# A change to a kernel

A Trainium2 kernel in raw Bass. Each change is traced through the code before it is run; then its result is given, and at the end why.

## The inputs

From the reference program:

~~~python
kernel_name = 'mk_gnn_resnorm_d2_gnn_r8_3acd85'
~~~

The reference program's inputs, by name, type and shape:

~~~text
x: float32 [12500, 32]
src: int32 [400000]
dst: int32 [400000]
edge_attr_32: float32 [400000, 32]
L0_gnn_W1: float32 [32, 32]
L0_gnn_att_s1: float32 [2, 16]
L0_gnn_att_d1: float32 [2, 16]
L0_gnn_b1: float32 [32]
L0_gnn_ea1: float32 [1]
L0_gnn_W2: float32 [32, 32]
L0_gnn_att_s2: float32 [2, 16]
L0_gnn_att_d2: float32 [2, 16]
L0_gnn_b2: float32 [32]
L0_gnn_W3: float32 [32, 32]
L0_gnn_att_s3: float32 [1, 32]
L0_gnn_att_d3: float32 [1, 32]
L0_gnn_b3: float32 [32]
L1_gnn_W1: float32 [96, 64]
L1_gnn_b1: float32 [64]
L1_gnn_W2: float32 [64, 32]
L1_gnn_b2: float32 [32]
~~~

## The kernel

This version passes the check below. Parts that the changes do not touch are left out, as marked.

~~~python
import concourse.bass as bass
from concourse import mybir
from contextlib import ExitStack
N_NODES, N_EDGES, F = 12500, 400000, 32
HID = 64
P = 128
NT = 98
NP = P * NT
NQ = 4
L = 512
SQ = 32
W = L // SQ
NB = 4
NI = 196 // NB
NC = 196
# ... lines 16 to 18 left out
TAILS = (352, 320)
NF = NC - len(TAILS)
FULL = NF * NQ * L
assert EP == N_EDGES and NF * L + sum(TAILS) == Q and all(0 < c <= L and c % SQ == 0 for c in TAILS)
ROW = F + 2
OW = F + 4
BIG = float(2 ** 126)
TU = 7
NU = NT // TU
TN = 14
NN = NT // TN
LEAD = L
SAMPLES = NT * 8
BLK = 7
NBLK = NT // BLK
KT = -(-(P * NBLK + SAMPLES) // P)
SLOTS = 14
assert LEAD == L
# ... lines 37 to 42 stand in the diff
def need(eng, sem, value):
    if isinstance(value, int) and value <= 0:
        return
    eng.wait_ge(sem, value)
def build(nc, I, out):
    fp32, bf16, i32 = mybir.dt.float32, mybir.dt.bfloat16, mybir.dt.int32
    ALU, ACT, AX = mybir.AluOpType, mybir.ActivationFunctionType, mybir.AxisListType
    ctx = ExitStack()
    with ctx:
# ... lines 52 to 54 left out
        def sb(name, shape, dt=fp32):
            return ctx.enter_context(nc.sbuf_tensor(name, shape, dt))
        def sem(name):
            return ctx.enter_context(nc.semaphore(name))
        def view(t, offset, dims, parts=P, p0=0):
            row = 1
            for n in t.shape[1:]:
                row *= n
            return bass.AP(tensor=t, offset=offset + p0 * row, ap=[[row, parts]] + dims)
        dstp = I["dst"]
        rrow = dram("rrow", (NC * NQ * L, 1), bf16)
        table = dram("table", (NP, F), fp32)
# ... lines 67 to 71 left out
        state = dram("state", (EP, OW), fp32)
        vmax = dram("vmax", (EP, F), fp32)
        ident = sb("ident", [P, P])
        qsel = sb("qsel", [P, P], bf16)
        nid = sb("nid", [P, NT])
        x_nm = sb("x_nm", [P, NT, F])
        x1_nm = sb("x1_nm", [P, NT, F])
        idx_all = sb("idx_all", [P, NC + NB, W], i32)
        start_nm = sb("start_nm", [P, NT])
        end_nm = sb("end_nm", [P, NT])
        has_nm = sb("has_nm", [P, NT])
        hasb_nm = sb("hasb_nm", [P, NT])
        cross_nm = sb("cross_nm", [P, NT, 3])
        last_nm = sb("last_nm", [P, NT], i32)
        scat_nm = sb("scat_nm", [P, NT], i32)
        tmp_a = sb("tmp_a", [P, NT])
        tmp_b = sb("tmp_b", [P, NT])
        tmp_c = sb("tmp_c", [P, NT])
        tmp_d = sb("tmp_d", [P, NT])
        past = sb("past", [P, NT])
# ... lines 92 to 110 left out
        nodebuf = sb("nodebuf", [P, 2 * TU * L])
        rowbuf = nodebuf[:, :].bitcast(i32).rearrange("p (t l) -> p t l", l=L)
        riota = view(nodebuf, 12 * L, [[1, SAMPLES]])
# ... lines 114 to 119 left out
        miota = sb("miota", [P, P])
# ... lines 121 to 125 left out
        rowidx = sb("rowidx", [P, KT], i32)
        bound = sb("bound", [P, KT, BLK])
        below = sb("below", [P, KT, BLK])
        is_i = sb("is_i", [P, KT, NBLK])
        nid_half = sb("nid_half", [P, NT])
# ... lines 131 to 136 stand in the diff
        r_sb = [sb(f"r_sb{b}", [P, L]) for b in range(2)]
        adf = [sb(f"adf{b}", [P, L]) for b in range(2)]
        u_sb = sb("u_sb", [P, L])
        pc = sb("pc", [P, L])
        mb = [sb(f"mb{b}", [P, L + 1]) for b in range(2)]
        s_b = [sb(f"s_b{b}", [P, L]) for b in range(2)]
        d_b = [sb(f"d_b{b}", [P, L]) for b in range(2)]
        dm_t = sb("dm_t", [P, 2, W, SQ])
        o_sb = [sb(f"o_sb{b}", [P, W, OW]) for b in range(2)]
        gx = g
        xd_in = [sb(f"xd_in{b}", [P, W, HID]) for b in range(2)]
# ... lines 148 to 151 left out
        ends = sb("ends", [P, 3, OW])
# ... lines 153 to 163 left out
        td = sb("td", [P, NT, 2])
        THX0 = NT * OW
        Z0 = THX0 + 2 * TN * HID
        Z1, Z2 = Z0 + TN * F, Z0 + 2 * TN * F
        assert Z2 + TN * F <= 2 * TU * L
        ng = view(nodebuf, 0, [[OW, NT], [1, OW]])
        thx = [view(nodebuf, THX0 + b * TN * HID, [[HID, TN], [1, HID]]) for b in range(2)]
# ... lines 171 to 176 stand in the diff
        sel_p = [view((xd_in + [dm_t])[t // 8], t % 8 * P, [[1, P]]) for t in range(KT)]
        sel_v = [(pc, h_sb[0], h_sb[1], r_sb[0], r_sb[1])[t // 5] for t in range(KT)]
        tdx = g + xd_in + [view(dm_t, 0, [[HID, W], [1, HID]])]
        bank = [ctx.enter_context(nc.psum_tensor(f"bank{k}", [P, 512], fp32)) for k in range(6)]
        xw = ctx.enter_context(nc.psum_tensor("xw", [P, 2, 512], fp32))
        p_r, p_ad, p_as = bank[0:2], bank[2], bank[3]
# ... lines 183 to 188 stand in the diff
            "xload", "x_t", "par0", "wrep", "wnode", "tickp", "samples", "sums", "ticks", "tickt", "aidx",
            "l1", "rowi", "bound", "cntv", "sel", "acc", "start", "wpe", "ticks2", "tickl")}
        q_row = [sem(f"q_row{k}") for k in range(KT)]
        E = {n: sem("e_" + n) for n in (
# ... lines 193 to 198 stand in the diff
            "ends", "dif", "exp", "zmin", "zexp", "var", "std", "xn", "pt", "xt", "pn",
            "tb", "tst0", "tst1", "chain", "headw", "out")}
        n_g = [sem(f"n_g{u}") for u in range(NU)]
        n_s = [sem(f"n_s{u}") for u in range(NN)]
        def tick(eng, which):
            eng.sem_inc(S[which], 1)
        block = ctx.enter_context(nc.Block())
        def chunk_rows(rows, v):
            if type(v) is int and v >= NF:
                return rows[NQ * first(v):NQ * first(v + 1), :].rearrange("(p j) w -> p (j w)", p=P)
            t = rows[0:FULL, :].rearrange("(v p j) w -> v p (j w)", p=P, j=W)
            return t[v, :, :] if isinstance(v, int) else t[bass.ds(v, 1), :, :].rearrange("v p k -> (v p) k")
        def cols(v, k=None):
            v = v if k is None else v * NB + k
            return TAILS[v - NF] if type(v) is int and v >= NF else L
        def before(v, k=None):
            v = v if k is None else v * NB + k
            return cols(v - 1) if type(v) is int and v > NF else L
        def chunk_tile(t, v, w):
            row = 1
            for n in t.shape[1:]:
                row *= n
            return bass.AP(tensor=t, offset=0, ap=[[row, P], [1, cols(v) // SQ * w]])
        def quarters(rows, v):
            if type(v) is int and v >= NF:
                return rows[NQ * first(v):NQ * first(v + 1), :].rearrange("(q l) w -> q (l w)", q=NQ)
            t = rows[0:FULL, :].rearrange("(v q l) w -> v q (l w)", q=NQ, l=L)
            return t[v, :, :] if isinstance(v, int) else t[bass.ds(v, 1), :, :].rearrange("v q k -> (v q) k")
# ... lines 227 to 230 left out
        def _(eng):
# ... lines 232 to 262 left out
            def later_inputs():
                for k in range(8):
                    at = (k // 2) * Q + (k % 2) * HALF * L
                    eng.dma_start(dt_[:, k, :], bass.AP(tensor=dstp.tensor, offset=LEAD + at - 1, ap=[[L, HALF], [1, L + 1]]))\
# ... lines 267 to 286 left out
                eng.dma_start(x_nm[:, :, :].rearrange("p t f -> p (t f)"), I["x"].rearrange("(p t) f -> p (t f)", t=NT)).then_inc(S["xload"], 16)
            def quarters_r(v):
                t = rrow.rearrange("(v q l) w -> v q (l w)", q=NQ, l=L)
                return t[v, :, 0:cols(v)] if isinstance(v, int) else t[bass.ds(v, 1), :, :].rearrange("v q k -> (v q) k")
            def load_r(v, b, s):
                eng.dma_start(r_in[b][:, 0:cols(v)], quarters_r(v)).then_inc(s, 16)
            def load_gat(layer, v, b):
                n = layer * NC + v
                need(eng, E["pad"], n - 1)
                tick(eng, "tickl")
                eng.dma_start(ad[b][:, 0:cols(v), :].rearrange("q e h -> q (e h)"), quarters(aux, v)).then_inc(E[f"ld{b}"], 16)
# ... lines 298 to 300 left out
            def node(step):
                n0 = step * NN
                if step:
                    if step < 4:
                        src = bass.AP(tensor=state.tensor, offset=(NQ * first(NC - 1) + TAILS[-1] - 1) * OW, ap=[[0, P], [TAILS[-1] * OW, 3], [1, OW]])
                        for b in range(2):
                            eng.wait_ge(E[f"st{b}"], done_st(step - 1))
                        eng.dma_start(ends[:, :, :], src).then_inc(D["ends"], 16)
                    else:
                        src = bass.AP(tensor=vmax.tensor, offset=(NQ * first(NC - 1) + TAILS[-1] - 1) * F, ap=[[0, P], [TAILS[-1] * F, 3], [1, F]])
                        for b in range(2):
                            eng.wait_ge(M[f"st{b}"], done_st(0))
                        eng.dma_start(ends[:, :, 0:F], src).then_inc(D["ends"], 16)
                if step == 4:
                    return
                w, w_d, h_tab, d_tab, h_src = (F, 2, table, adtable, th) if step < 3 else (HID, HID, tablex, adx, thx)
                for u in range(NN):
                    need(eng, D["tb"], n0 + u + 1)
                    tick(eng, "tickl")
                    d_src = td[:, u * TN:(u + 1) * TN, :] if step < 3 else tdx[u][:, 0:TN, :]
                    for t, k, src in ((d_tab, w_d, d_src), (h_tab, w, h_src[u % 2][:, :, :])):
                        tv = t.rearrange("(p t) c -> p (t c)", t=NT)
                        eng.dma_start(tv[:, u * k * TN:(u + 1) * k * TN], src.rearrange("p t c -> p (t c)")).then_inc(D[f"tst{u % 2}"], 16)
                if step == 0:
# ... lines 325 to 327 left out
                    for k in range(8):
                        at = (k % 2) * HALF * NQ * L + (k // 2) * L
                        n = min(HALF, NF - (k % 2) * HALF)
                        eng.dma_start(bass.AP(tensor=rrow.tensor, offset=at, ap=[[NQ * L, n], [1, L]]), rbf[0:n, k, :]).then_inc(S["rw"], 16)
                    for v, at, f, l, n in pieces:
                        eng.dma_start(bass.AP(tensor=rrow.tensor, offset=v * NQ * L + at, ap=[[NQ * L, 1], [L, NQ], [1, n]]),
                                      view(rbf, L + l, [[2 * L, NQ], [1, n]], parts=1, p0=f - HALF)).then_inc(S["rw"], 16)
                for u in range(NN):
                    eng.wait_ge(n_s[u], (step + 1) * TN * 16)
                for b in range(2):
                    eng.wait_ge(D[f"tst{b}"], TST[b][step + 1])
# ... lines 339 to 344 stand in the diff
                if layer == 0:
                    eng.wait_ge(S["rw"], 1 + 16 * (8 + len(pieces)))
                load_gat(layer, 0, 0)
                load_gat(layer, 1, 1)
                def steps(v, b):
                    if not isinstance(v, int) or v + 2 < NC:
                        load_gat(layer, v + 2, b)
                def fill_x(i):
                    if layer == 0:
                        w, total = 2112, EL * HID // P
                        assert total // w == NC // 2 - 1
                        eng.dma_start(wide_v[:, i * w:min(total, (i + 1) * w)] if isinstance(i, int) else wide_v[:, bass.ds(i * w, w)],
                                      wide[:, 0:min(w, total - i * w) if isinstance(i, int) else w]).then_inc(S["wide"], 16)
# ... lines 358 to 362 left out
                with eng.Fori(1, NC // 2 - 2) as i:
# ... lines 364 to 367 left out
            def load_mlp(v, b):
                need(eng, M["pre"], v * 2 - 2)
                tick(eng, "tickl")
# ... lines 371 to 373 left out
                eng.dma_start(xe_t[b][:, :], e_[v, :, :] if isinstance(v, int) else e_[bass.ds(v, 1), :, :].rearrange("v p l -> (v p) l"))\
# ... lines 375 to 379 left out
            with eng.Fori(1, NI - 1) as i:
# ... lines 381 to 386 left out
            for u in range(NU):
                eng.wait_ge(D["xn"], 3 * NN + u + 1)
                a, c = u * TU, (u + 1) * TU
                rows_out = out[0:(P - 1) * NT, :].rearrange("(p t) f -> p (t f)", t=NT)
# ... lines 391 to 394 left out
                if a < c:
                    eng.dma_start(out[(P - 1) * NT + a:(P - 1) * NT + c, :].rearrange("(p t) f -> p (t f)", p=1),
# ... lines 397 to 405 left out
        def _(eng):
            eng.memset(ident[:, :], 0.0).then_inc(S["blk"], 1)
            for o, pattern, base, mult in ((riota, [[BLK, SAMPLES]], 0, 0), (kid_last[:, :], [[BLK * P, KT]], BLK - 1, BLK),
                                           (blk_odd[:, :], [[2 * BLK, NBLK]], -1, 2 * BLK * NBLK), (j_half[:, :], [[1, BLK]], 0, 0),
                                           (kid[:, :], [[P, KT]], 0, 1), (miota[:, :], [[1, P]], 0, 0), (nid[:, :], [[1, NT]], 0, NT)):
                last = eng.iota(o, pattern=pattern, base=base, channel_multiplier=mult, allow_small_or_imprecise_dtypes=True)
            last.then_inc(S["const"], 1)
# ... lines 413 to 418 left out
            eng.affine_select(out=ident[:, :], in_=ident[:, :], compare_op=ALU.not_equal, fill=1.0,
# ... lines 420 to 434 left out
            def search():
                for t in range(KT):
                    eng.wait_ge(S["rowi"], t + 1)
                    eng.indirect_dma_start(row_ids[t], None, dst_rows,
                                           bass.IndirectOffsetOnAxis(ap=rowidx[:, t:t + 1], axis=0)).then_inc(q_row[t], 16)
            def gather_nodes(step):
                src, w = (state, OW) if step < 4 else (vmax, F)
                for t in range(NT):
                    eng.indirect_dma_start(ng[:, t, 0:w], None, src[:, :],
                                           bass.IndirectOffsetOnAxis(ap=last_nm[:, t:t + 1], axis=0)).then_inc(n_g[t // TU], 16)
            def scatter_nodes(step):
                for u in range(NN):
                    need(eng, D["tb"], step * NN + u + 1)
                    for t in range(TN):
                        at = u * TN + t
                        o, i_ = (aux, td[:, at, :]) if step < 3 else (auxx, tdx[u][:, t, :])
                        eng.indirect_dma_start(o[:, :], bass.IndirectOffsetOnAxis(ap=scat_nm[:, at:at + 1], axis=0),
# ... lines 452 to 471 left out
            def gather_edges(pass_, n, k, count=W):
                if pass_ == 3:
                    eng.wait_ge(n_s[k], 4 * TN * 16)
                need(eng, S["aidx"], n + 1)
                tick(eng, "tickp")
                for j in range(count):
                    o, t = (g[k][:, j // 2, (j % 2) * F:(j % 2 + 1) * F], table) if pass_ < 3 else (gx[k][:, j, :], tablex)
# ... lines 479 to 489 stand in the diff
            for k in range(NB):
                gather_edges(0, k, k)
            for layer in range(3):
                node(layer)
                gather_pass(layer)
            node(3)
            gather_pass(3)
# ... lines 497 to 502 stand in the diff
        def _(eng):
            eng.wait_ge(S["blk"], 7)
            def products(l):
                eng.matmul(bank[2 + l][:, 0:ROW], w_rep[l][:, :, :].rearrange("o a k -> o (a k)"), w_att[l][:, :],
# ... lines 507 to 510 left out
            for u in range(NN):
# ... lines 512 to 514 left out
                for k in range(4):
                    w = min(4, TN - 4 * k)
                    last = eng.matmul(p_n[u % 2 * 2 + k // 2][:, (k % 2) * 4 * ROW:((k % 2) * 4 + w) * ROW], x_t[u][0:w * F, k, :],
                                      w_node[0][0:w * F, 0:w, :].rearrange("p t c -> p (t c)"), start=True, stop=True)
                last.then_inc(D["pn"], 1)
            for t in range(KT):
                eng.wait_ge(S["sel"], t + 1)
                last = eng.matmul(p_start, sel_p[t], view(sel_v[t], t % 5 * NT, [[1, NT]]), start=(t == 0), stop=(t == KT - 1))
            last.then_inc(S["acc"], 1)
            eng.wait_ge(S["start"], 1)
            eng.matmul(p_next, ident[:, 1:P], start_nm[:, 0:2], start=True, stop=True).then_inc(S["acc"], 1)
# ... lines 526 to 529 left out
            def node(step):
                for u in range(NN):
# ... lines 532 to 535 left out
                    for k in range(4):
                        w = min(4, TN - 4 * k)
                        last = eng.transpose(p_t[0:w * F, k * P:(k + 1) * P],
                                             xn[b][:, 4 * k:4 * k + w, :].rearrange("p t f -> p (t f)"), ident[:, :])
                    last.then_inc(D["pt"], 1)
                    need(eng, D["xt"], m + 1)
                    need(eng, D["tb"], n)
                    for k in range(4):
# ... lines 544 to 548 left out
                            o, r = p_n[k][:, 0:w * 2 * HID], w_x[0:w * F, 0:w, :, :].rearrange("p t k c -> p (t k c)")
                        last = eng.matmul(o, xt[0:w * F, k, :], r, start=True, stop=True)
                    last.then_inc(D["pn"], 1)
            def restart_row(b, c):
                return eng.matmul(p_r[b][:, 0:c], qsel[0:NQ, :], r_in[b][:, 0:c], start=True, stop=True)
# ... lines 554 to 560 stand in the diff
                    need(eng, E["mn"], n - 1)
# ... lines 562 to 567 stand in the diff
                    last.then_inc(E["pad"], 1)
                def source(i, k):
                    v, b = i * NB + k, k % 2
                    n = v + layer * NC
                    need(eng, E["tin"], n + 1)
                    need(eng, E["u"], n)
                    c = cols(i, k)
                    eng.matmul(p_as[:, 0:c], w_as[layer][:, :], h_sb[b][:, 0:c], start=True, stop=True).then_inc(E["pas"], 1)
                front(0, 0)
                front(0, 1)
                source(0, 0)
# ... lines 579 to 590 stand in the diff
                source(NI - 1, NB - 1)
            node(3)
            def front(v, b):
                need(eng, M[f"ld{b}"], (v - b) * 24 + 48)
                need(eng, M["rs"], v - 1)
                tick(eng, "tickt")
                restart_row(b, cols(v)).then_inc(M["pr"], 1)
                for h in range(2):
                    need(eng, M["pre"], v * 2 + (h - 1))
                    eng.matmul(p_hid[h][:, 0:cols(v)], w_hid[:, h, :], xe_t[b][:, 0:cols(v)], start=True, stop=True).then_inc(M["phid"], 1)
            def back(v):
                need(eng, M["scan"], v)
                for h in range(2):
                    need(eng, M["rel"], v * 2 + (h + 1))
                    last = eng.matmul(p_v[:, 0:cols(v)], w_out[:, h, :], hid[h][:, 0:cols(v)], start=(h == 0), stop=(h == 1))
                last.then_inc(M["pv"], 1)
            front(0, 0)
            front(1, 1)
            back(0)
            with eng.Fori(1, NC // 2 - 1) as i:
                for b in range(2):
                    front(i * 2 + b, b)
                    back(i * 2 + (b - 1))
            for b in range(2):
                front(NC - 2 + b, b)
# ... lines 616 to 618 left out
        def _(eng):
            def copy(o, i):
                return eng.activation(o, i, ACT.Copy)
            eng.dma_start(idx_all[:, 0:NB, :], I["src"][:, 0:NB, :]).then_inc(S["src"], 16)
# ... lines 623 to 627 left out
            def take(u):
# ... lines 629 to 631 left out
                for k, w in ((0, 8), (1, TN - 8)):
                    p = p_n[b * 2 + k]
                    copy(th[b][:, 8 * k:8 * k + w, :], view(p, 0, [[ROW, w], [1, F]]))
                    last = copy(td[:, at + 8 * k:at + 8 * k + w, :], view(p, F, [[ROW, w], [1, 2]]))
                last.then_inc(D["tb"], 1)
# ... lines 637 to 642 left out
            eng.wait_ge(S["src"], 16)
            for k in range(NB):
                copy(idx[k][:, :], idx_all[:, k, :]).then_inc(S["aidx"], 1)
# ... lines 646 to 653 left out
            eng.dma_start(idx_all[:, NB:, :], I["src"][:, NB:, :]).then_inc(S["src"], 16)
            eng.wait_ge(S["par"], N_PAR * 16)
            eng.activation(ea_s[:, 1:2], ea_s[:, 0:1], ACT.Tanh).then_inc(S["act0"], 1)
            eng.wait_ge(S["src"], 32)
            def next_idx(v, k):
                src = idx_all[:, v + NB, :] if isinstance(v, int) else idx_all[:, bass.ds(v + NB, 1), :].rearrange("p c k -> p (c k)")
                copy(idx[k][:, :], src).then_inc(S["aidx"], 1)
            def node(step):
                for u in range(NN if step < 4 else NU):
# ... lines 663 to 676 left out
                    if step < 4:
                        need(eng, D["pt"], m + 1)
                        copy(xt[:, 0:3, :], p_t[:, 0:3 * P].rearrange("p (a b) -> p a b", a=3))
                        copy(xt[0:(TN - 12) * F, 3, :], p_t[0:(TN - 12) * F, 3 * P:4 * P]).then_inc(D["xt"], 1)
# ... lines 681 to 683 left out
                        if step < 3:
                            for k, w in ((0, 8), (1, TN - 8)):
                                copy(th[b][:, 8 * k:8 * k + w, :], view(p_n[k], 0, [[ROW, w], [1, F]]))
                                last = copy(td[:, at + 8 * k:at + 8 * k + w, :], view(p_n[k], F, [[ROW, w], [1, 2]]))
                        else:
                            for k in range(4):
                                w = min(4, TN - 4 * k)
                                copy(thx[b][:, 4 * k:4 * k + w, :], view(p_n[k], 0, [[2 * HID, w], [1, HID]]))
                                last = copy(tdx[u][:, 4 * k:4 * k + w, :], view(p_n[k], HID, [[2 * HID, w], [1, HID]]))
                        last.then_inc(D["tb"], 1)
# ... lines 694 to 699 stand in the diff
                    need(eng, E["pr"], n + 1)
                    need(eng, E["mb"], n - 1)
                    c = cols(i, k)
                    copy(r_sb[b][:, 0:c], p_r[b][:, 0:c]).then_inc(E["rs"], 1)
                def refill(i, k):
                    v = i * NB + k
                    need(eng, E["tin"], v + (layer * NC + 1))
                    tick(eng, "ticks")
                    next_idx(v, k)
                def exps(i, k):
                    n = i * NB + (layer * NC + k)
                    need(eng, E["dif"], n + 1)
                    c = cols(i, k)
                    eng.activation(xw[:, 0, 0:c], xw[:, 0, 0:c], ACT.Exp).then_inc(E["exp"], 1)
                    eng.activation(pc[:, 0:c], xw[:, 1, 0:c], ACT.Exp).then_inc(E["exp"], 1)
                def sloped(i, k):
# ... lines 716 to 718 left out
                    c = cols(i, k)
                    eng.activation(u_sb[:, 0:c], xw[:, 0, 0:c], ACT.Copy, scale=slope).then_inc(E["u2"], 1)
                def ends_in(i, k):
# ... lines 722 to 725 left out
                    w = cols(v) // SQ
                    copy(view(o_sb[b], F, [[2, 2], [OW, w], [1, 2]]), view(dm_t, 0, [[W * SQ, 2], [SQ, w], [16, 2]])).then_inc(E["dm"], 1)
                def ends_out(i, k):
# ... lines 729 to 732 left out
                    tick(eng, "ticks")
                    eng.dma_start(chunk_rows(state, v), chunk_tile(o_sb[b], v, OW)).then_inc(E[f"st{b}"], 16)
                slope = 0.01 if layer == 0 else 0.2
                def chunk(i, k):
                    exps(i, k)
                    if layer or type(i) is not int or i * NB + k > 0:
                        refill(i if k + 1 < NB else i + 1, (k + 1) % NB)
                    restart(i if k + 2 < NB else i + 1, (k + 2) % NB)
                    ends_in(i, k)
                    sloped(i if k + 1 < NB else i + 1, (k + 1) % NB)
                    ends_out(i, k)
# ... lines 744 to 746 left out
                restart(0, 0)
                restart(0, 1)
                if layer:
                    refill(0, 0)
# ... lines 751 to 758 stand in the diff
                    ends_in(NI - 1, k)
                    ends_out(NI - 1, k)
                    refill(NI - 1, k + 1)
                    sloped(NI - 1, k + 1)
                    if k + 2 < NB:
                        restart(NI - 1, k + 2)
                exps(NI - 1, NB - 1)
                ends_in(NI - 1, NB - 1)
                ends_out(NI - 1, NB - 1)
            node(3)
            def rs(v, b):
                need(eng, M["pr"], v + 1)
                need(eng, M["scan"], v - 1)
                copy(r_sb[b][:, 0:cols(v)], p_r[b][:, 0:cols(v)]).then_inc(M["rs"], 1)
            def rel(v):
                for h in range(2):
# ... lines 775 to 777 left out
                    eng.activation(hid[h][:, 0:cols(v)], p_xs[h][:, 0:cols(v)], ACT.Relu, bias=b_hid[:, h:h + 1]).then_inc(M["rel"], 1)
            def store(v, b):
                need(eng, M["out"], v + 1)
                tick(eng, "ticks")
                eng.dma_start(chunk_rows(vmax, v), chunk_tile(o_sb[b], v, F)).then_inc(M[f"st{b}"], 16)
            def mlp(i, k, refill=True):
                v, b = i * NB + k, k % 2
                if not isinstance(v, int) or v + 1 < NC:
# ... lines 786 to 790 left out
                if not isinstance(v, int) or v > 0:
# ... lines 792 to 795 left out
            with eng.Fori(1, NI - 1) as i:
                for k in range(NB):
                    mlp(i, k)
            for k in range(NB):
                mlp(NI - 1, k, refill=False)
# ... lines 801 to 803 left out
        def _(eng):
# ... lines 805 to 810 left out
            for l in range(3):
                last = v_.memset(w_att[l][:, :], 0.0)
            last.then_inc(S["zero"], 1)
            for l in range(3):
                v_.memset(w_node[l][:, :, :], 0.0)
            for t in (w_hid, w_out, w_x):
                last = v_.memset(t[tuple([slice(None)] * len(t.shape))], 0.0)
            last.then_inc(S["zero"], 1)
            v_.memset(eps[:, :], LN_EPS)
            link(v_.memset(end_nm[:, NT - 1:NT], float(EP)))
# ... lines 821 to 824 left out
            def floor_of(o, x, div):
                link(v_.tensor_scalar(o, x, 1.0 / div, 0.5 / div - 0.5, ALU.mult, ALU.add))
                link(v_.tensor_scalar(o, o, ROUND, None, ALU.add))
                link(v_.tensor_scalar(o, o, -ROUND, None, ALU.add))
            scratch = lambda width, k=0: view(x1_nm, (3 if k % 2 else 1) * SAMPLES, [[1, width]])
            def row(t):
# ... lines 831 to 839 left out
            def pairs():
                link(v_.tensor_scalar(pair_row[:, :], row_cnt[:, :], 1.0, -1.0, ALU.max, ALU.add))
                link(v_.tensor_tensor(pair_blk[:, :], kid[:, :], pair_row[:, :], ALU.subtract))
                v_.scalar_tensor_tensor(bound[:, :, :], view(pair_blk, 0, [[1, KT], [0, BLK]]), float(BLK), view(j_half, 0, [[0, KT], [1, BLK]]),
                                        ALU.mult, ALU.add).then_inc(S["bound"], 1)
# ... lines 845 to 854 left out
            def place(t):
                v_.tensor_scalar(sel_p[t], miota[:, :], pair_p[:, t:t + 1], None, ALU.is_equal)
                v_.tensor_tensor(view(sel_v[t], t % 5 * NT, [[BLK, NBLK], [1, BLK]]), view(is_i, t * NBLK, [[1, NBLK], [0, BLK]]),
                                 view(below, t * BLK, [[0, NBLK], [1, BLK]]), ALU.mult).then_inc(S["sel"], 1)
# ... lines 859 to 923 left out
            for q in range(NQ):
                last = v_.memset(same_head[0][q * F:(q + 1) * F, q * F:(q + 1) * F], 1.0)
# ... lines 926 to 931 left out
            for q in range(NQ):
                last = v_.memset(rbf[0:1, 2 * q, 0:1], -BIG)
            last.then_inc(S["rw"], 1)
            eng.wait_ge(S["par"], N_PAR * 16)
            for l in range(3):
                last = v_.tensor_scalar(w_as[l][:, :], same_head[1 if l < 2 else 0][:, :], att_col[l][:, 0:1], None, ALU.mult)
            link(last)
            for l in (1, 2):
                last = weights(l)
            last.then_inc(S["wrep"], 1)
# ... lines 942 to 961 left out
            def lk(ins):
                nchain[0] += 1
                ins.then_inc(D["chain"], 1)
                eng.wait_ge(D["chain"], nchain[0])
# ... lines 966 to 968 left out
            def node_tile(step, u):
# ... lines 970 to 976 left out
                tick(eng, "ticks2")
                flat = lambda t: t[:, :, :, :].rearrange("p a t h -> p a (t h)")
                zt, z2t, et = z[:, 0:T, :], z2[:, 0:T, :], e_sb[:, 0:T, :]
                if step == 4:
                    def crossing(q):
                        return view(ends, q * OW, [[0, T], [1, F]]), view(cross_nm, at * 3 + q, [[3, T], [0, F]])
                    lk(v_.tensor_tensor(et, *crossing(0), ALU.min))
                    for q in (1, 2):
                        lk(v_.tensor_tensor(z2t, *crossing(q), ALU.min))
                        lk(v_.tensor_tensor(et, et, z2t, ALU.max))
                    lk(v_.tensor_tensor(et, et, view(bias2, 0, [[0, T], [1, F]]), ALU.add))
                    lk(v_.tensor_tensor(et, et, view(hasb_nm, at, [[1, T], [0, F]]), ALU.min))
                    lk(v_.tensor_tensor(et, et, x1_nm[:, at:at + T, :], ALU.max))
# ... lines 990 to 993 left out
                if step < 4:
                    lk(v_.tensor_copy(m4[:, 0, :, :], ng[:, at:at + T, F + 2:OW]))
                    cross_b = view(cross_nm, at * 3, [[1, 3], [3, T], [0, 2]])
                    lk(v_.tensor_tensor(m4[:, 1:4, :, :], cross_b, view(ends, F + 2, [[OW, 3], [0, T], [1, 2]]), ALU.min))
                    lk(v_.tensor_reduce(nm[:, :, :].rearrange("p t h -> p (t h)"), view(m4, 0, [[1, 2 * T], [2 * T, 4]]), AX.X, ALU.max))
                    v_.tensor_tensor(flat(m4), flat(m4), view(nm, 0, [[0, 4], [1, 2 * T]]), ALU.subtract).then_inc(D["dif"], 1)
                    need(eng, D["exp"], n - NN + 1)
                    v_.tensor_tensor(d4[:, 0, :, :], w4[:, 0, :, :], ng[:, at:at + T, F:F + 2], ALU.mult)
                    lk(v_.tensor_tensor(d4[:, 1:4, :, :], w4[:, 1:4, :, :], view(ends, F, [[OW, 3], [0, T], [1, 2]]), ALU.mult))
                    lk(v_.tensor_reduce(dn[:, :, :].rearrange("p t h -> p (t h)"), view(d4, 0, [[1, 2 * T], [2 * T, 4]]), AX.X, ALU.add))
                    lk(v_.tensor_scalar(dn[:, :, :], dn[:, :, :], 1e-16, None, ALU.add))
                    lk(v_.reciprocal(dn[:, :, :], dn[:, :, :]))
                    lk(v_.tensor_tensor(dn[:, :, :], dn[:, :, :], view(has_nm, at, [[1, T], [0, 2]]), ALU.mult))
                    lk(v_.tensor_tensor(flat(k4), flat(w4), view(dn, 0, [[0, 4], [1, 2 * T]]), ALU.mult))
# ... lines 1008 to 1011 left out
                    lk(v_.tensor_tensor(by_head(nodebuf, Z0, F), by_head(nodebuf, at * OW, OW), coef(0), ALU.mult))
                    for q in range(3):
                        lk(v_.tensor_tensor(by_head(nodebuf, Z1, F), by_head(ends, q * OW, 0), coef(q + 1), ALU.mult))
                        lk(v_.tensor_tensor(zt, zt, z2t, ALU.add))
                    lk(v_.tensor_tensor(zt, zt, view(bias[step - 1], 0, [[0, T], [1, F]]), ALU.add))
                if step == 1:
                    lk(v_.tensor_scalar(zt, zt, ea_s[:, 3:4], None, ALU.mult))
                    lk(v_.scalar_tensor_tensor(zt, zt, 0.05, zt, ALU.mult, ALU.add))
                if step in (1, 2):
                    v_.tensor_scalar(z2t, zt, 0.0, None, ALU.min).then_inc(D["zmin"], 1)
                    need(eng, D["zexp"], n - NN + 1)
                    lk(v_.scalar_tensor_tensor(zt, zt, 0.0, e_sb, ALU.max, ALU.add))
                    lk(v_.tensor_scalar(zt, zt, -1.0, 3.0, ALU.add, ALU.min))
                    v_.tensor_scalar(xn[b], zt, -3.0, None, ALU.max).then_inc(D["xn"], 1)
                    return
                if step == 4:
                    lk(v_.tensor_tensor(zt, ng[:, at:at + T, 0:F], view(bias2, 0, [[0, T], [1, F]]), ALU.add))
                    lk(v_.tensor_tensor(zt, zt, view(hasb_nm, at, [[1, T], [0, F]]), ALU.min))
                    lk(v_.tensor_tensor(zt, zt, et, ALU.max))
                lk(v_.tensor_tensor(zt, zt, x_in[:, at:at + T, :], ALU.add))
                lk(v_.tensor_reduce(row2[:, 0:T], zt, AX.X, ALU.add))
                lk(v_.scalar_tensor_tensor(zt, view(row2, 0, [[1, T], [0, F]]), -1.0 / F, zt, ALU.mult, ALU.add))
                lk(v_.tensor_tensor(z2t, zt, zt, ALU.mult))
                v_.tensor_reduce(row1[:, 0:T], z2t, AX.X, ALU.add).then_inc(D["var"], 1)
                need(eng, D["std"], (step - 3) * NN + u + 1)
                lk(v_.reciprocal(row2[:, 0:T], std[:, 0:T]))
                if step == 3:
                    lk(v_.tensor_tensor(xn[b], zt, view(row2, 0, [[1, T], [0, F]]), ALU.mult))
                    v_.tensor_copy(x1_nm[:, at:at + T, :], xn[b]).then_inc(D["xn"], 1)
# ... lines 1041 to 1050 stand in the diff
                        eng.wait_ge(e_g[k][h], gathered(layer, i, k, h))
                    c, w = cols(i, k), cols(i, k) // SQ
                    v_.transpose(view(h_sb[b], 0, [[1, w], [w, SQ]]), view(g[k], 0, [[F, w], [1, F]])).then_inc(E["tin"], 1)
                def lead(i, k):
                    b, c, e = k % 2, cols(i, k), before(i, k)
                    n = i * NB + (layer * NC + k)
                    if layer or type(i) is not int or i * NB + k > 1:
                        turn(i, k)
# ... lines 1059 to 1062 left out
                def logits(i, k):
                    b = k % 2
                    c = cols(i, k)
# ... lines 1066 to 1070 left out
                    e = before(i, k)
# ... lines 1072 to 1081 left out
                def sums(i, k):
                    v, b = i * NB + k, k % 2
                    c, w, e = cols(i, k), cols(i, k) // SQ, before(i, k)
                    n = v + layer * NC
                    need(eng, E["exp"], n * 2 + 2)
                    v_.tensor_tensor_scan(d_b[b][:, 0:c], pc[:, 0:c], xw[:, 0, 0:c], d_b[1 - b][:, e - 1:e], ALU.mult, ALU.add).then_inc(E["d"], 1)
                    need(eng, E["d"], n + 1)
                    v_.tensor_tensor(xw[:, 0, 0:c], xw[:, 0, 0:c], h_sb[b][:, 0:c], ALU.mult).then_inc(E["ph"], 1)
                    need(eng, E["ph"], n + 1)
                    v_.tensor_tensor_scan(s_b[b][:, 0:c], pc[:, 0:c], xw[:, 0, 0:c], s_b[1 - b][:, e - 1:e], ALU.mult, ALU.add).then_inc(E["s"], 1)
                    need(eng, E["dm"], n)
                    v_.transpose(dm_t[:, 0, 0:w, :], view(d_b[b], 0, [[1, w], [w, SQ]])).then_inc(E["td"], 1)
                    v_.transpose(dm_t[:, 1, 0:w, :], view(mb[b], 1, [[1, w], [w, SQ]])).then_inc(E["tm"], 1)
# ... lines 1095 to 1113 stand in the diff
                    lead(NI - 1, k + 1)
                logits(NI - 1, NB - 1)
                sums(NI - 1, NB - 1)
            eng.wait_ge(E["ts"], 3 * NC)
            eng.wait_ge(E["tm"], 3 * NC)
            node(3)
            def rows(v, b):
                c, w = cols(v), cols(v) // SQ
                need(eng, M[f"ld{b}"], (v - b) * 24 + 48)
                for h in range(2):
                    need(eng, M["xds"], v * 2 + h)
                    v_.transpose(view(xw, 0, [[1, w], [w, SQ]]), xd_in[b][:, 0:w, h * F:(h + 1) * F]).then_inc(M["txd"], 1)
# ... lines 1126 to 1129 left out
                    v_.tensor_tensor_scan(xds[b][h][:, 0:c], r_sb[b][:, 0:c], p_xd[:, 0:c], xds[1 - b][h][:, before(v) - 1:before(v)], ALU.min, ALU.max).then_inc(M["xds"], 1)
# ... lines 1131 to 1135 left out
            def mlp(i, k, more=True):
                v, b = i * NB + k, k % 2
                c, w = cols(v), cols(v) // SQ
                for h in range(2):
                    eng.wait_ge(e_g[k][h], gathered(3, i, k, h))
                for h in range(2):
                    need(eng, M["rel"], v * 2 + (h - 1))
                    o = view(bank[2], 0, [[1, w], [w, SQ]]) if h == 0 else view(xw, L, [[1, w], [w, SQ]])
# ... lines 1144 to 1151 left out
                v_.tensor_tensor_scan(s_b[b][:, 0:c], r_sb[b][:, 0:c], p_v[:, 0:c], s_b[1 - b][:, before(v) - 1:before(v)], ALU.min, ALU.max).then_inc(M["scan"], 1)
                need(eng, M["scan"], v + 1)
                need(eng, M[f"st{b}"], (v - b) * 8)
                v_.transpose(view(o_sb[b], 0, [[F, w], [1, SQ]]), view(s_b[b], 0, [[1, w], [w, SQ]])).then_inc(M["out"], 1)
# ... lines 1156 to 1158 left out
            with eng.Fori(1, NI - 1) as i:
                for k in range(NB):
                    mlp(i, k)
            for k in range(NB):
                mlp(NI - 1, k, more=k < NB - 1)
            node(4)
_INS = ["x", "src", "dst", "edge_attr_32"] + [f"L0_gnn_{n}{l}" for l in (1, 2, 3) for n in ("W", "att_s", "att_d", "b")] \
    + ["L0_gnn_ea1", "L1_gnn_W1", "L1_gnn_b1", "L1_gnn_W2", "L1_gnn_b2"]
def kernel(**inputs):
# ... lines 1168 to 1177 left out
    for u in range(NN):
        for k in range(4):
            w = min(4, TN - 4 * k)
            at = u * TN + 4 * k
            x_t[u // 2, 0:w * F, (u % 2 * 4 + k) * P:(u % 2 * 4 + k + 1) * P] = \
                laid["x"].reshape(P, NT, F)[:, at:at + w].transpose(1, 2, 0).reshape(w * F, P)
# ... lines 1184 to 1210 left out
~~~

## The check

Each version is built for the chip and then run in the instruction-level simulator with its race detector on. The run must end, and the outputs must be finite and agree with the reference within bounds. A version can fail by a data race, a semaphore race, a deadlock, NaN or inf, wrong values, a read of memory that it has not written, or a refusal by the build. The simulator fills memory that was never written with NaN and refuses most reads of bytes that still belong to an earlier tile.

## Change 1, to the kernel above

~~~diff
--- before.py
+++ after.py
@@ -37,6 +37,9 @@
 LAST_P = (N_NODES - (P - 1) * NT)
 LN_EPS = 1e-5
 HALF = NC // 2
+PICKS = 2 * (NI - 2)
+PARTS = 14
+PT = NT // PARTS
 ROUND = float(3 * 2 ** 22)
 def first(v):
     return min(v, NF) * L + sum(TAILS[:max(0, v - NF)])
@@ -131,6 +134,8 @@
         sign_sum = sb("sign_sum", [P, NT])
         idx = [sb(f"idx{k}", [P, W], i32) for k in range(NB)]
         g = [sb(f"g{k}", [P, W, HID]) for k in range(NB)]
+        where_all = sb("where_all", [P, NC, 2])
+        where = [sb(f"where{b}", [P, 2]) for b in range(2)]
         ad = [sb(f"ad{b}", [NQ, L, 2]) for b in range(2)]
         h_sb = [sb(f"h_sb{b}", [P, L]) for b in range(2)]
         r_in = [sb(f"r_in{b}", [NQ, L], bf16) for b in range(2)]
@@ -171,6 +176,11 @@
         z, z2, e_sb = (view(nodebuf, at, [[F, TN], [1, F]]) for at in (Z0, Z1, Z2))
         xn = [view(xe_t[b], 0, [[F, TN], [1, F]]) for b in range(2)]
         xt = view(u_sb, 0, [[P, 4], [1, P]])
+        tab_sb = view(nodebuf, 0, [[F, NT], [1, F]])
+        picked = [view(nodebuf, NT * OW + b * PT * F, [[F, PT], [1, F]]) for b in range(2)]
+        one_p = view(nodebuf, NT * OW + 2 * PT * F, [[1, P]])
+        one_e = view(nodebuf, NT * OW + 2 * PT * F + P, [[1, P]])
+        one_t = view(nodebuf, NT * OW + 2 * PT * F + 2 * P, [[1, NT]])
         spare = s_b + d_b + adf + [u_sb]
         row_ids = [rowbuf[:, t, :] if t < SLOTS else spare[t - SLOTS][:, :].bitcast(i32) for t in range(KT)]
         x_t = [view(g[u // 2], u % 2 * 4 * P, [[P, 4], [1, P]]) for u in range(NN)]
@@ -183,6 +193,8 @@
         p_hid, p_v = (bank[4], bank[5]), bank[3]
         p_xd, p_xs = xw[:, 0, :], (bank[2][:, :], xw[:, 1, :])
         p_t, p_n = bank[0], bank[1:5]
+        p_part = [bank[4][:, b * 256:b * 256 + PT * F] for b in range(2)]
+        p_pick, p_one = bank[5][:, 0:PT * F], bank[5][:, 256:256 + P]
         p_start, p_next = bank[5][:, 0:NT], bank[5][0:P - 1, P:P + 2]
         S = {n: sem("q_" + n) for n in (
             "scat", "const", "zero", "par", "blk", "wide", "fill", "src", "tiles", "dve", "rw", "d0", "act0",
@@ -193,6 +205,7 @@
             "ld0", "ld1", "pr", "rs", "pad", "tin", "adf", "pas", "u", "u2", "lm", "mbc", "mb", "mn", "dif", "exp",
             "d", "ph", "s", "ts", "td", "tm", "dm", "st0", "st1")}
         e_g = [[sem(f"e_g{k}{h}") for h in range(2)] for k in range(NB)]
+        C = {n: sem("c_" + n) for n in ("tab", "all", "where", "one", "turn", "one_e", "part", "mul", "sum", "row")}
         M = {n: sem("m_" + n) for n in (
             "ld0", "ld1", "pr", "rs", "txd", "xds", "pre", "txs", "z", "phid", "rel", "pv", "scan", "out", "st0", "st1")}
         D = {n: sem("n_" + n) for n in (
@@ -339,6 +352,8 @@
                 t, o = (adtable, aux) if step < 3 else (adx, auxx)
                 for q in range(NQ):
                     eng.dma_start(o[q * L:q * L + 1, :], t[bass.ds(head[q], 1), :]).then_inc(D["headw"], 16)
+                if step < 3:
+                    eng.dma_start(tab_sb, table.rearrange("(p t) c -> p t c", t=NT)).then_inc(C["tab"], 16)
                 eng.wait_ge(D["headw"], 16 * NQ * (step + 1))
             for layer in range(3):
                 node(layer)
@@ -479,11 +494,15 @@
                     eng.indirect_dma_start(o, None, t[:, :],
                                            bass.IndirectOffsetOnAxis(ap=idx[k][:, j:j + 1], axis=0)).then_inc(e_g[k][j // (W // 2)], 16)
             def gather_pass(pass_):
-                with eng.Fori(1 if pass_ == 0 else 0, NI - 1) as i:
+                few = W - 1 if pass_ < 3 else W
+                for i in range(1 if pass_ == 0 else 0, 2):
                     for k in range(NB):
-                        gather_edges(pass_, i * NB + (pass_ * NC + k), k)
+                        gather_edges(pass_, i * NB + (pass_ * NC + k), k, few if i == 1 and k == 3 else W)
+                with eng.Fori(2, NI - 1) as i:
+                    for k in range(NB):
+                        gather_edges(pass_, i * NB + (pass_ * NC + k), k, few if k % 2 else W)
                 for k in range(NB):
-                    gather_edges(pass_, NC - NB + (pass_ * NC + k), k, cols(NI - 1, k) // SQ)
+                    gather_edges(pass_, NC - NB + (pass_ * NC + k), k, few if k == 1 else cols(NI - 1, k) // SQ)
             search()
             for b in range(2):
                 eng.wait_ge(D[f"tst{b}"], TST[b][1])
@@ -497,6 +516,17 @@
             node(4)
         def gathered(pass_, i, k, h):
             last = min(W // 2, max(0, cols(NI - 1, k) // SQ - h * (W // 2))) * 16
+            if h and k % 2:
+                skipped = NI - 2
+                if pass_ == 3:
+                    before = 3 * ((NI - 1) * (W // 2 * 16) + last - skipped * 16)
+                    return before + (NI - 1) * (W // 2 * 16) + last if type(i) is int and i == NI - 1 else i * (W // 2 * 16) + before + W // 2 * 16
+                before = pass_ * ((NI - 1) * (W // 2 * 16) + last - skipped * 16)
+                if type(i) is int and i == NI - 1:
+                    return before + (NI - 1) * (W // 2 * 16) + last - skipped * 16
+                if type(i) is int and i == 0:
+                    return before + W // 2 * 16
+                return i * ((W // 2 - 1) * 16) + (before + W // 2 * 16 + (16 if k == 1 else 0))
             before = pass_ * ((NI - 1) * (W // 2 * 16) + last)
             return before + (NI - 1) * (W // 2 * 16) + last if type(i) is int and i == NI - 1 else i * (W // 2 * 16) + before + W // 2 * 16
         @block.tensor
@@ -554,7 +584,29 @@
             for layer in range(3):
                 if layer:
                     node(layer)
-                def front(i, k):
+                def turned(i, j):
+                    c = i * 2 + (layer * PICKS + j - 2)
+                    if type(i) is int and i == 1 and j == 0:
+                        eng.wait_ge(C["tab"], 16 * (layer + 1))
+                    need(eng, C["one"], i * 4 + (layer * (PICKS + 1) + j - 2) * 2 + 2)
+                    need(eng, C["row"], c)
+                    eng.transpose(p_one, one_p, ident[:, :]).then_inc(C["turn"], 1)
+                def parts(i, j, h):
+                    c = layer * PICKS + j - 2
+                    def product(t):
+                        need(eng, C["mul"], i * (2 * PARTS) + (c * PARTS + t - 1))
+                        eng.matmul(p_part[t % 2], one_e, view(nodebuf, t * PT * F, [[1, PT * F]]), start=True, stop=True).then_inc(C["part"], 1)
+                    if h == 0:
+                        need(eng, C["one_e"], i * 2 + (c + 1))
+                        product(0)
+                        product(1)
+                    for t in range(h * PARTS // 2, (h + 1) * PARTS // 2):
+                        need(eng, C["mul"], i * (2 * PARTS) + (c * PARTS + t + 1))
+                        eng.matmul(p_pick, ident[:, :], view(nodebuf, NT * OW + t % 2 * PT * F, [[1, PT * F]]),
+                                   start=(t == 0), stop=(t == PARTS - 1)).then_inc(C["sum"], 1)
+                        if t + 2 < PARTS:
+                            product(t + 2)
+                def front(i, k, pick=False):
                     v, b = i * NB + k, k % 2
                     n = v + layer * NC
                     need(eng, E[f"ld{b}"], (v - b) * 16 + (layer * NC * 16 + 32))
@@ -562,6 +614,8 @@
                     tick(eng, "tickt")
                     c = cols(i, k)
                     restart_row(b, c).then_inc(E["pr"], 1)
+                    if pick:
+                        parts(i if k > 1 else i - 1, 0 if k > 1 else 1, k % 2)
                     need(eng, E["adf"], n)
                     for h in range(2):
                         last = eng.matmul(p_ad[:, 0:c], ad_sel[:, h, :], view(ad[b], h, [[2, c]], parts=NQ), start=(h == 0), stop=(h == 1))
@@ -579,12 +633,20 @@
                 for k in range(2, NB):
                     front(0, k)
                     source(0, k - 1)
-                with eng.Fori(1, NI - 1) as i:
+                for k in range(NB):
+                    front(1, k, k > 1)
+                    source(1 - (k == 0), (k - 1) % NB)
+                    if k % 2:
+                        turned(1, k // 2)
+                with eng.Fori(2, NI - 1) as i:
                     for k in range(NB):
-                        front(i, k)
+                        front(i, k, True)
                         source(i - (k == 0), (k - 1) % NB)
-                front(NI - 1, 0)
+                        if k % 2:
+                            turned(i, k // 2)
+                front(NI - 1, 0, True)
                 source(NI - 2, NB - 1)
+                parts(NI - 2, 1, 1)
                 for k in range(1, NB):
                     source(NI - 1, k - 1)
                     front(NI - 1, k)
@@ -694,6 +756,16 @@
             for layer in range(3):
                 if layer:
                     node(layer)
+                def pick_rows(i, j):
+                    c = layer * (PICKS + 1) + j - 2
+                    v = i * NB + (NB + 1 if j else 3)
+                    need(eng, C["one"], i * 4 + c * 2)
+                    tick(eng, "ticks")
+                    src = where_all[:, v, :] if isinstance(v, int) else where_all[:, bass.ds(v, 1), :].rearrange("p c k -> p (c k)")
+                    copy(where[j][:, :], src).then_inc(C["where"], 1)
+                def pick_turned(i, j):
+                    need(eng, C["turn"], i * 2 + (layer * PICKS + j - 1))
+                    copy(one_e, p_one).then_inc(C["one_e"], 1)
                 def restart(i, k):
                     b = k % 2
                     n = i * NB + (layer * NC + k)
@@ -751,8 +823,15 @@
                 sloped(0, 0)
                 for k in range(NB):
                     chunk(0, k)
+                    if k == 1:
+                        if layer == 0:
+                            eng.wait_ge(C["all"], 1)
+                        pick_rows(1, 0)
                 with eng.Fori(1, NI - 1) as i:
                     for k in range(NB):
+                        if k % 2 == 0:
+                            pick_turned(i, k // 2)
+                            pick_rows(i + k // 2, 1 - k // 2)
                         chunk(i, k)
                 for k in range(NB - 1):
                     exps(NI - 1, k)
@@ -1041,10 +1120,34 @@
                 else:
                     v_.tensor_tensor(x1_nm[:, at:at + T, :], zt, view(row2, 0, [[1, T], [0, F]]), ALU.mult).then_inc(D["xn"], 1)
             per_node()
+            eng.wait_ge(S["src"], 32)
+            row_p, row_t = (view(where_all, h, [[2, NC]]) for h in range(2))
+            lk(v_.tensor_copy(row_t, view(idx_all, W - 1, [[W, NC]])))
+            lk(v_.tensor_scalar(row_p, row_t, 1.0 / NT, 0.5 / NT - 0.5, ALU.mult, ALU.add))
+            lk(v_.tensor_scalar(row_p, row_p, ROUND, None, ALU.add))
+            lk(v_.tensor_scalar(row_p, row_p, -ROUND, None, ALU.add))
+            v_.scalar_tensor_tensor(row_t, row_p, -float(NT), row_t, ALU.mult, ALU.add).then_inc(C["all"], 1)
             for layer in range(3):
                 if layer:
                     node(layer)
                 slope = 0.01 if layer == 0 else 0.2
+                def ones(i, j):
+                    need(eng, C["where"], i * 2 + (layer * (PICKS + 1) + j - 1))
+                    v_.tensor_scalar(one_t, miota[:, 0:NT], where[j][:, 1:2], None, ALU.is_equal).then_inc(C["one"], 1)
+                    v_.tensor_scalar(one_p, miota[:, :], where[j][:, 0:1], None, ALU.is_equal).then_inc(C["one"], 1)
+                def keep(i, j, h):
+                    c = layer * PICKS + j - 2
+                    for t in range(h * PARTS // 2, (h + 1) * PARTS // 2):
+                        need(eng, C["part"], i * (2 * PARTS) + (c * PARTS + t + 1))
+                        if t > 1:
+                            need(eng, C["sum"], i * (2 * PARTS) + (c * PARTS + t - 1))
+                        p = bank[4]
+                        v_.tensor_tensor(picked[t % 2], view(p, t % 2 * 256, [[F, PT], [1, F]]),
+                                         view(nodebuf, NT * OW + 2 * PT * F + 2 * P + t * PT, [[1, PT], [0, F]]), ALU.mult).then_inc(C["mul"], 1)
+                def row_out(i, j):
+                    k = 1 if j else 3
+                    need(eng, C["sum"], i * (2 * PARTS) + ((layer * PICKS + j - 1) * PARTS))
+                    v_.tensor_reduce(g[k][:, W // 2 - 1, F:2 * F], view(bank[5], 0, [[1, F], [F, PT]]), AX.X, ALU.add).then_inc(C["row"], 1)
                 def turn(i, k):
                     b = k % 2
                     for h in range(2):
@@ -1095,19 +1198,26 @@
                     need(eng, E["s"], n + 1)
                     need(eng, E[f"st{b}"], (v - b) * 8 + layer * NC * 8)
                     v_.transpose(view(o_sb[b], 0, [[OW, w], [1, SQ]]), view(s_b[b], 0, [[1, w], [w, SQ]])).then_inc(E["ts"], 1)
-                def chunk(i, k):
+                def chunk(i, k, pick=False):
                     logits(i, k)
+                    if pick:
+                        keep(i, k // 2, k % 2)
                     lead(i if k + 1 < NB else i + 1, (k + 1) % NB)
                     sums(i, k)
+                    if pick and k % 2:
+                        row_out(i, k // 2)
+                        ones(i + k // 2, 1 - k // 2)
+                        need(eng, C["row"], i * 2 + (layer * PICKS + k // 2 - 1))
                 if layer == 0:
                     turn(0, 0)
                     turn(0, 1)
                 lead(0, 0)
                 for k in range(NB):
                     chunk(0, k)
+                ones(1, 0)
                 with eng.Fori(1, NI - 1) as i:
                     for k in range(NB):
-                        chunk(i, k)
+                        chunk(i, k, True)
                 for k in range(NB - 1):
                     logits(NI - 1, k)
                     sums(NI - 1, k)
~~~

### Trace

1. The hunks, in order.
   - Constants: PICKS = 94, PARTS = 14, PT = 7.
   - New SBUF: `where_all` [P,196,2] and two `where` tiles.
   - Views in `nodebuf`: `tab_sb`, `picked`, `one_p`, `one_e`, `one_t`.
   - PSUM views: `p_part` in bank 4, `p_pick` and `p_one` in bank 5.
   - Semaphores `C`.
   - Sync: load of `table` into `tab_sb`.
   - GpSimd: one gather fewer (`few`) in odd-k chunks, with new `gathered` counts.
   - TensorE: `turned`, `parts`.
   - ScalarE: `pick_rows`, `pick_turned`.
   - VectorE: `where_all` arithmetic, `ones`, `keep`, `row_out`.

2. Placement. `nodebuf` has 2*7*512 = 7168 columns. `tab_sb` takes 0..3135. `NT * OW` = 3528, so `picked` takes 3528..3975, `one_p` 3976..4103, `one_e` 4104..4231 and `one_t` 4232..4329. None overlap. The new tiles add under 2 KiB per partition.

3. Does the load of `tab_sb` overtake the stores of `table` or the users of `nodebuf`? It is issued after the waits on `n_s[u]` and `D[f"tst{b}"]`, so the table has landed. In step 0 the scatters need indices derived from the searched rows. In steps 1 and 2 the last `tb` follows the last read of `ng`. TensorE waits `C["tab"]` at 16*(layer+1) in `turned(1, 0)`. The next `gather_nodes` needs the completed state stores, which follow the picks. Closed.

4. Arithmetic of a pick. `row_t` starts as the node number of slot W-1, `row_p` is its floor over 98, and `row_t` ends as the remainder. `one_p[e, p]` is transposed to `p_one[p, e]` and copied to `one_e`. As lhsT against a table slice, it gives row e's 7*32 = 224 values. `keep` masks by `one_t`, the identity matmuls sum 14 parts in `p_pick`, and `row_out` reduces over PT. The destination `g[k][:, 7, F:2F]` equals the skipped gather's j = 15 target. Values are right.

5. Which chunks are skipped? `pick_rows` with j = 0 uses v = 4i+3, and with j = 1 v = 4i+5. The gathers drop one for k = 3 at i = 1..47, and for k = 1 at i = 2..48, which is 47 each, `NI - 2`. Pass 0 counts, h = 1: k = 3, i = 1 gives 112+128 = 240 = 128+112. k = 1, i = 1 gives 256, and i = 2 gives 368. For i = 48, k = 1: 48*128+128-752 is met. k = 3 ends with 32, the 10-slot tail. Pass 3 starts from three reduced totals. These close.

6. Can the new waits deadlock? `ones(1,0)` waits `where` >= 1, given after ScalarE's `chunk(0,1)`. `turned(1,0)` waits `one` >= 4-4+2 = 2 and `row` 0. `pick_turned(1,0)` waits `turn` >= 1. `parts(1,0,0)` stands in `front(1,2)` after `restart_row` and before the `adf` wait, while `keep(1,0,0)` stands before `lead(1,1)`, so the `adf` circle is absent. `ones(1,1)` takes `one` to 4, and `turned(1,1)` asks 4 and `row` >= 1. Iteration 2 asks 6 and 2. The last trip runs `ones(48,0)` as an extra, giving 95 pairs per layer. Layer 1 asks `one` >= 4+93*2+2 = 192, which is 190 plus its own two. The bodies of `lead` and `logits` are partly left out, but no printed wait closes a cycle.

7. Is the row ready for the transpose? `row_out(1,0)` writes `g[3]` at the end of `chunk(1,1)`, `C["row"]` >= 1 is awaited, and `turn(1,3)` runs in `chunk(1,2)`. The pick for `g[1]` of i = 2 is finished in `chunk(1,3)`, before `lead(2,1)`. Closed by the line `need(eng, C["row"], ...)`.

8. Bank 5. ScalarE reads `p_one`, then TensorE's `product(0)` waits `one_e`, so `p_pick` writes start after that copy. VectorE reads `p_pick` in `row_out` after all 14 sums. The next transpose into the bank waits `C["row"]`. No two engines are in bank 5 together.

9. Bank 4: does VectorE read it while TensorE writes? `p_part` is `bank[4][:, b * 256:b * 256 + PT * F]`, so both buffers share one 2 KiB bank and all four quadrants. First pick: `product(0)` raises `part` to 1. `product(1)` needs `mul` >= 0, already met, and writes columns 256..479. `keep` with t = 0 needs only `part` >= 1 and reads columns 0..223. Nothing orders this read against `product(1)`.

10. A middle trip, t = 5. TensorE waits `mul` >= 6, issues the sum, then issues `product(7)`, whose need is `mul` >= 6. VectorE's `keep` for t = 6 needs `part` >= 7 (`product(6)`) and `sum` >= 5, all met. It reads half 0 of bank 4 while `product(7)` writes half 1. The bytes differ and the bank is the same. The PSUM page of the Trainium skill states that two different engines in one bank and quadrant at once collide even at disjoint columns, and that guarding must be by bank. The waits guard only each 256-column half.

11. Byte hazards beside it: `picked[t % 2]` is rewritten only after `sum` >= t-1, and `p_part[t % 2]` only after `mul` >= t-1. `one_t` is written before `C["one"]`, which `turned` awaits and `part` transitively follows. `where[j]` is rewritten after the `one` count of its last use. These close, leaving the bank alone.

12. Weighing: counts, values and the wait order hold. The one fault met is in the first pick of layer 0, where `keep` may read bank 4 during `product(1)`, and it recurs in the steady ping-pong. The forecast is a PSUM bank conflict between TensorE and VectorE. The remaining doubt is whether the check reports a conflict with disjoint columns.

Verdict before the run: it fails with a data race (chance of passing: 24 in 100).

### Result

The version failed with a data race.

~~~text
PsumBankConflict: PSUM bank conflict (core 0): DVE READ(bank4) and the earlier PE WRITE(bank4) both use PSUM bank 4, partitions 0-31, and nothing orders them: the earlier instruction is PE instruction #80 and engine DVE is only synchronized with PE instructions through #79.
Prior Instruction I-6573 :  PE Matmult out=[dt.float32@bank4_set+256:[[512, 128], [1, 224]]] in=[dt.float32@nodebuf_set+224:[[7168, 128], [1, 224]], dt.float32@nodebuf_set+4104:[[7168, 128], [1, 128]]] start_tensor_calc=True stop_tensor_calc=True tile_size=(128, 128) tile_position=(0, 0)  update:S[c_part]++1
Current Instruction I-11039 : DVE TensorTensor wait:S[c_part]>=R[DVE_tmp_11036] out=[dt.float32@nodebuf_set+3528:[[7168, 128], [1, 224]]] in=[dt.float32@bank4_set:[[512, 128], [1, 224]], dt.float32@nodebuf_set+4232:[[7168, 128], [1, 7], [0, 32]]] op=AluOpType.mult  update:S[c_mul]++1
~~~

## Trying a fix

Steps 9 and 10 found it: PE #80 is `product(1)`, writing `bank4_set+256`, and DVE I-11039 is the first `keep`, synchronized only through #79, `product(0)`. A repair can hold every product until all earlier bank 4 reads end; bank 5 is already used by `p_pick`.

~~~diff
--- before.py
+++ after.py
@@ -595,16 +595,15 @@
                     c = layer * PICKS + j - 2
                     def product(t):
-                        need(eng, C["mul"], i * (2 * PARTS) + (c * PARTS + t - 1))
+                        need(eng, C["mul"], i * (2 * PARTS) + (c * PARTS + t))
                         eng.matmul(p_part[t % 2], one_e, view(nodebuf, t * PT * F, [[1, PT * F]]), start=True, stop=True).then_inc(C["part"], 1)
                     if h == 0:
                         need(eng, C["one_e"], i * 2 + (c + 1))
                         product(0)
-                        product(1)
                     for t in range(h * PARTS // 2, (h + 1) * PARTS // 2):
                         need(eng, C["mul"], i * (2 * PARTS) + (c * PARTS + t + 1))
                         eng.matmul(p_pick, ident[:, :], view(nodebuf, NT * OW + t % 2 * PT * F, [[1, PT * F]]),
                                    start=(t == 0), stop=(t == PARTS - 1)).then_inc(C["sum"], 1)
-                        if t + 2 < PARTS:
-                            product(t + 2)
+                        if t + 1 < PARTS:
+                            product(t + 1)
                 def front(i, k, pick=False):
                     v, b = i * NB + k, k % 2
~~~

`product(t)` now waits until all earlier products of every pick have been multiplied, and `keep` t waits for that product, so the engines alternate in bank 4. The first half still issues `product(7)`, which the second half's first `keep` needs, so the halves cannot deadlock. The totals stay at 14 per pick, and `product(0)` asks 0 at first and 94*14 in layer 1. The remaining risk is a later fault hidden by the first, in left-out lines or in the gather counts. Chance of passing: 79 in 100.

The patched version passed the check.

The passed run confirms that the bank 4 conflict is gone and that no second fault was hidden behind it in the simulator; the patched version was not run on a chip. The patch cures the fault: `product(t)` now follows the read of part t-1. It gives up the overlap of the next product with that read, while the picks and the dropped gathers stay. The three edits were run only together.

## Why change 1 failed

The deciding rule is in the Trainium skill's PSUM page: guard by bank and quadrant, because different engines collide even at disjoint columns. Before the change, no printed line of the three edge passes used bank 4.

A chip would be harmed if the accesses met: that page reports the collision error and mostly wrong reads. On a chip this was not run.

The trace in hindsight. Step 9 decided it. Step 10's pair, `product(7)` against `keep` t = 6, holds by the same waits, but the run stopped earlier.

The counts of steps 5 and 6 recompute: 240, 256, 368, 5520, 95 pairs, 192. Step 3 leans on left-out lines of `node` (`gather_nodes` itself is printed in full, but the waits before its call are not), and step 6 on left-out parts of `lead` and `logits`.

The result settles step 12's doubt: the check does report a bank conflict at disjoint columns. The failing run does not settle the values or the absence of deadlock. The patched version's pass supports the values and the unchanged gather counts, and shows that its own, tighter waits do not deadlock.

To carry over. When a change ping-pongs a PSUM buffer between TensorE and a reader on another engine, work out which bank and which 32-partition quadrants each half occupies. If both halves share one bank and a quadrant, waits that guard only each half leave the next write unordered with the current read.
